# A change to a kernel

A Trainium2 kernel in Tile for eight cores. Each change is traced through the code before it is run; then its result is given, and at the end why.

## The inputs

From the reference program:

~~~python
kernel_name = 'mk_sandwich_d1_jaxref_r4_e464f4'
def setup_float32(seed: int=0):
    np.random.seed(seed)
    _w = jnp.asarray
    def _L0_attn_setup():
        import jax, jax.numpy as jnp
        import numpy as np
        EPS = 1e-06
        N_HEADS = 16
        def _stable_softmax(x):
            x_max = jax.lax.stop_gradient(jnp.max(x, axis=-1, keepdims=True))
            exp_x = jnp.exp(jnp.clip(x - x_max, -50.0, 50.0))
            return exp_x / (jnp.sum(exp_x, axis=-1, keepdims=True) + EPS)
        key = jax.random.key(0)
        k1, k2, k3 = jax.random.split(key, 3)
        B, S, D = (2, 512, 256)
        x = jax.random.normal(k1, (B, S, D), dtype=jnp.float32)
        Wqkv = jax.random.normal(k2, (3 * D, D), dtype=jnp.float32) * 0.02
        Wout = jax.random.normal(k3, (D, D), dtype=jnp.float32) * (0.02 / np.sqrt(2))
        return {'x': x, 'Wqkv': Wqkv, 'Wout': Wout}
    _L0_attn_in = _L0_attn_setup()
    def _L0_ffn_setup():
        import jax, jax.numpy as jnp
        import numpy as np
        D_IN, D_HID = (256, 1024)
        def _ternary(key, shape):
            return jax.random.randint(key, shape, -1, 2).astype(jnp.float32)
        def _tlin(x, w, s):
            return jnp.einsum('bsi,oi->bso', x, w) * s
        key = jax.random.key(0)
        ks = jax.random.split(key, 12)
        inv = lambda fan: 1.0 / np.sqrt(fan).astype(np.float32)
        return {'x': jax.random.normal(ks[0], (4, 512, D_IN), dtype=jnp.float32), 'w1_w': _ternary(ks[1], (D_HID, D_IN)), 'w1_s': jax.random.uniform(ks[2], (D_HID,), dtype=jnp.float32) * inv(D_IN), 'w2_w': _ternary(ks[3], (D_HID, D_IN)), 'w2_s': jax.random.uniform(ks[4], (D_HID,), dtype=jnp.float32) * inv(D_IN), 'h1_w': _ternary(ks[5], (D_HID, D_HID)), 'h1_s': jax.random.uniform(ks[6], (D_HID,), dtype=jnp.float32) * inv(D_HID), 'h2_w': _ternary(ks[7], (D_HID, D_HID)), 'h2_s': jax.random.uniform(ks[8], (D_HID,), dtype=jnp.float32) * inv(D_HID), 'w3_w': _ternary(ks[9], (D_IN, D_HID)), 'w3_s': jax.random.uniform(ks[10], (D_IN,), dtype=jnp.float32) * inv(D_HID)}
    _L0_ffn_in = _L0_ffn_setup()
    _d = {'L0_attn_x': _L0_attn_in['x'], 'L0_attn_Wqkv': _L0_attn_in['Wqkv'], 'L0_attn_Wout': _L0_attn_in['Wout'], 'L0_ffn_w1_w': _L0_ffn_in['w1_w'], 'L0_ffn_w1_s': _L0_ffn_in['w1_s'], 'L0_ffn_w2_w': _L0_ffn_in['w2_w'], 'L0_ffn_w2_s': _L0_ffn_in['w2_s'], 'L0_ffn_h1_w': _L0_ffn_in['h1_w'], 'L0_ffn_h1_s': _L0_ffn_in['h1_s'], 'L0_ffn_h2_w': _L0_ffn_in['h2_w'], 'L0_ffn_h2_s': _L0_ffn_in['h2_s'], 'L0_ffn_w3_w': _L0_ffn_in['w3_w'], 'L0_ffn_w3_s': _L0_ffn_in['w3_s']}
    _x0 = _d['L0_attn_x']
    _d['L0_attn_x'] = jax.random.normal(jax.random.fold_in(jax.random.key(0), 1), (4, 1024, 256), dtype=_x0.dtype)
    del _x0
    return _d
def setup_inputs():
    return {k: jnp.asarray(v).astype(jnp.bfloat16) for k, v in setup_float32(0).items()}
~~~

## The kernel

This version passes the check below.

~~~python
import concourse.bass as bass
import concourse.tile as tile
from concourse import mybir
BF = mybir.dt.bfloat16
F32 = mybir.dt.float32
ALU = mybir.AluOpType
ACT = mybir.ActivationFunctionType
PSUM = bass.MemoryType.PSUM
def input_shard_spec():
    return {"L0_attn_x": (("core_a", "core_b"), None, None)}
def kernel(tc, ins, outs):
    nc = tc.nc
    x = ins["L0_attn_x"]
    out = outs[0]
    import contextlib
    with contextlib.ExitStack() as es:
        cp = es.enter_context(tc.tile_pool(name="const", bufs=1))
        wk = es.enter_context(tc.tile_pool(name="work", bufs=2))
        pp = es.enter_context(tc.tile_pool(name="pt", bufs=4))
        ps_s = es.enter_context(tc.tile_pool(name="ps_s", bufs=2, space=PSUM))
        ps_av = es.enter_context(tc.tile_pool(name="ps_av", bufs=1, space=PSUM))
        ps_m = es.enter_context(tc.tile_pool(name="ps_m", bufs=3, space=PSUM))
        body(tc, nc, ins, out, x, cp, wk, pp, ps_s, ps_av, ps_m)
def body(tc, nc, ins, out, x, cp, wk, pp, ps_s, ps_av, ps_m):
    pid = nc.sync.partition_id()
    half = pid % 2
    xs = cp.tile([128, 8, 256], BF, name="xs")
    xf = x[0, :, :]
    own = nc.sync.snap(half * 512)
    oth = nc.sync.snap(512 - half * 512)
    nc.sync.dma_start(out=xs[:, 0:4, :], in_=xf[bass.ds(own, 512), :].rearrange("(t p) d -> p t d", p=128))
    nc.sync.dma_start(out=xs[:, 4:8, :], in_=xf[bass.ds(oth, 512), :].rearrange("(t p) d -> p t d", p=128))
    def wT(name, rows, cols):
        t = cp.tile([128, cols // 128, rows], BF, name=name + "T")
        nc.sync.dma_start_transpose(out=t[:], in_=ins[name][:, :])
        return t
    wqkvT = wT("L0_attn_Wqkv", 768, 256)
    woT = wT("L0_attn_Wout", 256, 256)
    w1T = wT("L0_ffn_w1_w", 1024, 256)
    w2T = wT("L0_ffn_w2_w", 1024, 256)
    h1T = wT("L0_ffn_h1_w", 1024, 1024)
    h2T = wT("L0_ffn_h2_w", 1024, 1024)
    w3T = wT("L0_ffn_w3_w", 256, 1024)
    srow = cp.tile([32, 128], BF, name="srow")
    for i, n in enumerate(["w1_s", "w2_s", "h1_s", "h2_s"]):
        nc.scalar.dma_start(out=srow[i * 8:(i + 1) * 8, :], in_=ins["L0_ffn_" + n][:].rearrange("(m p) -> m p", p=128))
    w3s = cp.tile([128, 256], BF, name="w3s")
    nc.scalar.dma_start(out=w3s[:], in_=ins["L0_ffn_w3_s"][:].unsqueeze(0).to_broadcast([128, 256]))
    ident = cp.tile([128, 128], BF, name="ident")
    nc.gpsimd.memset(ident[:], 1.0)
    nc.gpsimd.affine_select(out=ident[:], in_=ident[:], compare_op=ALU.is_equal, fill=0.0, base=0, pattern=[[-1, 128]], channel_multiplier=1)
    msk = cp.tile([128, 2, 4], F32, name="msk")
    nc.gpsimd.memset(msk[:], 1.0)
    nc.gpsimd.affine_select(out=msk[:], in_=msk[:], compare_op=ALU.is_ge, fill=0.0, base=0, pattern=[[-64, 2], [-16, 4]], channel_multiplier=1)
    nc.gpsimd.affine_select(out=msk[:], in_=msk[:], compare_op=ALU.is_ge, fill=0.0, base=15, pattern=[[64, 2], [16, 4]], channel_multiplier=-1)
    m4 = cp.tile([128, 4], F32, name="m4")
    nc.gpsimd.tensor_tensor(out=m4[:], in0=msk[:, 0, :], in1=msk[:, 1, :], op=ALU.add)
    mhalf = cp.tile([128, 8], F32, name="mhalf")
    nc.gpsimd.memset(mhalf[:], -0.5)
    def rstd_of(mv, n, tag):
        ve = wk.tile([128, n], F32, name="ve" + tag)
        nc.gpsimd.tensor_scalar(out=ve[:], in0=mv[:, :, 1], scalar1=1e-5, scalar2=None, op0=ALU.add)
        r = wk.tile([128, n], F32, name="r" + tag)
        nc.gpsimd.tensor_tensor(out=r[:], in0=ve[:], in1=mhalf[:, 0:n], op=ALU.pow)
        return r
    mv1 = cp.tile([128, 8, 2], F32, name="mv1")
    for t in range(8):
        st = wk.tile([128, 6], F32, name="st")
        nc.vector.bn_stats(out=st[:], in_=xs[:, t, :])
        nc.vector.bn_aggr(out=mv1[:, t, :], in_=st[:])
    xT = cp.tile([128, 2, 1024], BF, name="xT")
    for hf in range(2):
        r1 = rstd_of(mv1[:, hf * 4:(hf + 1) * 4, :], 4, "1")
        pT = ps_m.tile([128, 2, 512], BF, name="pm")
        for i in range(4):
            t = hf * 4 + i
            xn = wk.tile([128, 256], BF, name="xn")
            nc.vector.tensor_scalar(out=xn[:], in0=xs[:, t, :], scalar1=mv1[:, t, 0:1], scalar2=r1[:, i:i + 1], op0=ALU.subtract, op1=ALU.mult)
            for d in range(2):
                nc.tensor.transpose(out=pT[:, d, i * 128:(i + 1) * 128], in_=xn[:, d * 128:(d + 1) * 128], identity=ident[:])
        nc.vector.tensor_copy(out=xT[:, :, hf * 512:(hf + 1) * 512], in_=pT[:])
    pS = ps_m.tile([128, 32], BF, name="pm")
    nc.tensor.transpose(out=pS[:], in_=srow[:], identity=ident[0:32, 0:32])
    sc = cp.tile([128, 4, 8], F32, name="sc")
    nc.vector.tensor_copy(out=sc[:].rearrange("p a b -> p (a b)"), in_=pS[:])
    sc1h = cp.tile([128, 8], F32, name="sc1h")
    nc.gpsimd.tensor_scalar(out=sc1h[:], in0=sc[:, 0, :], scalar1=0.5, scalar2=None, op0=ALU.mult)
    s12 = cp.tile([128, 8], F32, name="s12")
    nc.gpsimd.tensor_tensor(out=s12[:], in0=sc1h[:], in1=sc[:, 1, :], op=ALU.mult)
    KT = [cp.tile([128, 1024], BF, name=f"KT{g}") for g in range(2)]
    Qm = [cp.tile([128, 4, 4, 128], BF, name=f"Qm{g}") for g in range(2)]
    V = cp.tile([128, 8, 16, 17], BF, name="V")
    nc.gpsimd.memset(V[:, :, :, 16:17], 1.0)
    for g in range(2):
        pq = ps_m.tile([128, 512], F32, name="pm")
        for d in range(2):
            nc.tensor.matmul(pq[:], lhsT=wqkvT[:, d, g * 128:(g + 1) * 128], rhs=xT[:, d, 0:512], start=d == 0, stop=d == 1)
        qt = wk.tile([128, 512], BF, name="qt")
        nc.vector.tensor_copy(out=qt[:], in_=pq[:])
        for j in range(4):
            nc.vector.tensor_scalar(out=Qm[g][:, :, j, :], in0=qt[:].rearrange("p (b q) -> p b q", q=128), scalar1=m4[:, j:j + 1], scalar2=None, op0=ALU.mult)
        for hf in range(2):
            pk = ps_m.tile([128, 512], F32, name="pm")
            for d in range(2):
                nc.tensor.matmul(pk[:], lhsT=wqkvT[:, d, 256 + g * 128:256 + (g + 1) * 128], rhs=xT[:, d, hf * 512:(hf + 1) * 512], start=d == 0, stop=d == 1)
            nc.vector.tensor_copy(out=KT[g][:, hf * 512:(hf + 1) * 512], in_=pk[:])
    for t in range(8):
        pv = ps_m.tile([128, 256], F32, name="pm")
        for d in range(2):
            nc.tensor.matmul(pv[:], lhsT=xT[:, d, t * 128:(t + 1) * 128], rhs=wqkvT[:, d, 512:768], start=d == 0, stop=d == 1)
        nc.vector.tensor_copy(out=V[:, t, :, 0:16], in_=pv[:].rearrange("p (h d) -> p h d", d=16))
    fin = cp.tile([128, 4, 256], BF, name="fin")
    def attention(b):
        av = ps_av.tile([128, 16, 17], F32, name="av")
        for kt in range(8):
            for g in range(2):
                s = ps_s.tile([128, 8, 128], F32, name="s")
                for r in range(2):
                    nc.tensor.matmul(s[:, r * 4:(r + 1) * 4, :], lhsT=KT[g][r * 64:(r + 1) * 64, kt * 128:(kt + 1) * 128],
                                     rhs=Qm[g][r * 64:(r + 1) * 64, b, :, :], start=True, stop=True)
                P = pp.tile([128, 8, 128], BF, name="P")
                nc.scalar.activation(out=P[:], in_=s[:], func=ACT.Exp, scale=0.25)
                for h in range(8):
                    H = g * 8 + h
                    nc.tensor.matmul(av[:, H, :], lhsT=P[:, h, :], rhs=V[:, kt, H, :], start=(kt == 0 and g == 0 and h == 0),
                                     stop=(kt == 7 and g == 1 and h == 7), skip_group_check=True)
        return av
    def post(b, av):
        den = wk.tile([128, 16], F32, name="den")
        nc.vector.tensor_scalar(out=den[:], in0=av[:, :, 16], scalar1=1e-6, scalar2=None, op0=ALU.add)
        rden = wk.tile([128, 16], F32, name="rden")
        nc.vector.reciprocal(out=rden[:], in_=den[:])
        o = wk.tile([128, 16, 16], BF, name="o")
        nc.vector.tensor_tensor(out=o[:], in0=av[:, :, 0:16], in1=rden[:].unsqueeze(2).to_broadcast([128, 16, 16]), op=ALU.mult)
        pT = ps_m.tile([128, 2, 128], BF, name="pm")
        of = o[:].rearrange("p h d -> p (h d)")
        for d in range(2):
            nc.tensor.transpose(out=pT[:, d, :], in_=of[:, d * 128:(d + 1) * 128], identity=ident[:])
        oT = wk.tile([128, 2, 128], BF, name="oT")
        nc.vector.tensor_copy(out=oT[:], in_=pT[:])
        pa = ps_m.tile([128, 256], F32, name="pm")
        for d in range(2):
            nc.tensor.matmul(pa[:], lhsT=oT[:, d, :], rhs=woT[:, d, :], start=d == 0, stop=d == 1)
        st = wk.tile([128, 6], F32, name="st2")
        mv = wk.tile([128, 1, 2], F32, name="mv2")
        nc.vector.bn_stats(out=st[:], in_=pa[:])
        nc.vector.bn_aggr(out=mv[:, 0, :], in_=st[:])
        r = rstd_of(mv, 1, "2")
        t = wk.tile([128, 256], F32, name="t2")
        nc.vector.tensor_scalar(out=t[:], in0=pa[:], scalar1=mv[:, 0, 0:1], scalar2=r[:, 0:1], op0=ALU.subtract, op1=ALU.mult)
        x1 = wk.tile([128, 256], F32, name="x1")
        nc.vector.tensor_tensor(out=x1[:], in0=t[:], in1=xs[:, b, :], op=ALU.add)
        st = wk.tile([128, 6], F32, name="st3")
        mv = wk.tile([128, 1, 2], F32, name="mv3")
        nc.vector.bn_stats(out=st[:], in_=x1[:])
        nc.vector.bn_aggr(out=mv[:, 0, :], in_=st[:])
        r = rstd_of(mv, 1, "3")
        xn = wk.tile([128, 256], BF, name="xn3")
        nc.vector.tensor_scalar(out=xn[:], in0=x1[:], scalar1=mv[:, 0, 0:1], scalar2=r[:, 0:1], op0=ALU.subtract, op1=ALU.mult)
        pT = ps_m.tile([128, 2, 128], BF, name="pm")
        for d in range(2):
            nc.tensor.transpose(out=pT[:, d, :], in_=xn[:, d * 128:(d + 1) * 128], identity=ident[:])
        x1T = wk.tile([128, 2, 128], BF, name="x1T")
        nc.vector.tensor_copy(out=x1T[:], in_=pT[:])
        return x1, x1T
    def ffn(b, x1, x1T):
        hT = wk.tile([128, 8, 128], BF, name="hT")
        for mh in range(4):
            p1 = ps_m.tile([128, 2, 2, 128], F32, name="pm")
            for w, W in enumerate((w1T, w2T)):
                for mi in range(2):
                    m = mh * 2 + mi
                    for d in range(2):
                        nc.tensor.matmul(p1[:, w, mi, :], lhsT=W[:, d, m * 128:(m + 1) * 128], rhs=x1T[:, d, :], start=d == 0, stop=d == 1)
            t = wk.tile([128, 2, 128], F32, name="tanh")
            for mi in range(2):
                m = mh * 2 + mi
                nc.scalar.activation(out=t[:, mi, :], in_=p1[:, 0, mi, :], func=ACT.Tanh, scale=sc1h[:, m:m + 1])
            u = wk.tile([128, 2, 128], F32, name="u")
            nc.vector.scalar_tensor_tensor(out=u[:], in0=t[:], scalar=1.0, in1=p1[:, 0, :, :], op0=ALU.add, op1=ALU.mult)
            for mi in range(2):
                m = mh * 2 + mi
                nc.vector.scalar_tensor_tensor(out=hT[:, m, :], in0=p1[:, 1, mi, :], scalar=s12[:, m:m + 1], in1=u[:, mi, :], op0=ALU.mult, op1=ALU.mult)
        cur = hT
        for li, W in enumerate((h1T, h2T)):
            nxt = wk.tile([128, 8, 128], BF, name=f"g{li}")
            for mh in range(2):
                p = ps_m.tile([128, 4, 128], F32, name="pm")
                for mi in range(4):
                    m = mh * 4 + mi
                    for k in range(8):
                        nc.tensor.matmul(p[:, mi, :], lhsT=W[:, k, m * 128:(m + 1) * 128], rhs=cur[:, k, :], start=k == 0, stop=k == 7)
                for mi in range(4):
                    m = mh * 4 + mi
                    nc.scalar.activation(out=nxt[:, m, :], in_=p[:, mi, :], func=ACT.Gelu, scale=sc[:, 2 + li, m:m + 1])
            cur = nxt
        py = ps_m.tile([128, 256], F32, name="pm")
        for k in range(8):
            nc.tensor.matmul(py[:], lhsT=cur[:, k, :], rhs=w3T[:, k, :], start=k == 0, stop=k == 7)
        y = wk.tile([128, 256], F32, name="y")
        nc.vector.tensor_tensor(out=y[:], in0=py[:], in1=w3s[:], op=ALU.mult)
        st = wk.tile([128, 6], F32, name="st4")
        mv = wk.tile([128, 1, 2], F32, name="mv4")
        nc.vector.bn_stats(out=st[:], in_=y[:])
        nc.vector.bn_aggr(out=mv[:, 0, :], in_=st[:])
        r = rstd_of(mv, 1, "4")
        t = wk.tile([128, 256], F32, name="t4")
        nc.vector.tensor_scalar(out=t[:], in0=y[:], scalar1=mv[:, 0, 0:1], scalar2=r[:, 0:1], op0=ALU.subtract, op1=ALU.mult)
        nc.vector.tensor_tensor(out=fin[:, b, :], in0=t[:], in1=x1[:], op=ALU.add)
    for b in range(4):
        av = attention(b)
        x1, x1T = post(b, av)
        ffn(b, x1, x1T)
    every = cp.tile([128, 8, 1024], BF, name="every")
    with tc.collective(replica_groups=[list(range(8))], shared_outs=[every[:]], sems=1) as cc:
        (recv,) = cc.sems
        inc = cc.remote_dma_broadcast_einops(every[:], fin[:].rearrange("p b d -> p (b d)"), remote_sem=recv, repeat="R p f -> S p R f")
        cc.wait_inc(recv, inc, acquire=[every[:]])
    o4 = out[:, :, :].flatten_outer_dims().rearrange("(r b p) d -> p r b d", p=128, b=4)
    for r in range(8):
        eng = nc.sync if r % 2 == 0 else nc.scalar
        eng.dma_start(out=o4[:, r, :, :], in_=every[:, r, :].rearrange("p (b d) -> p b d", d=256))
~~~

## The check

Each version is built for the chip and then run in the instruction-level simulator with its race detector on. The run must end, and the outputs must be finite and agree with the reference within bounds. A version can fail by a data race, a semaphore race, a deadlock, NaN or inf, wrong values, a read of memory that it has not written, or a refusal by the build. The simulator fills memory that was never written with NaN and refuses most reads of bytes that still belong to an earlier tile. Tile gives a tile its slot at its first write; tiles of one tag take their slots in the order in which the code first writes them, while other ready work may be reordered; a deadlock over slots is found when the kernel is built. The race detector takes semaphore waits and drains, with what follows from them, as order. Queue order serves between TensorE's matmuls and transposes, except in the row-tile case below; on another engine it does not order a compute instruction's write after an earlier compute instruction's read, whatever the distance. It also counts as data races, when nothing orders them, two engines on one PSUM bank and 32-partition quadrant, reads included; two matmuls from different row tiles of one tiling mode into one bank and quadrant; and two Pool instructions in which different Q7 cores both read or both write the same 16 partitions, the cores being counted from each operand's start partition. A wait on an engine's compute instruction covers its earlier compute instructions. Most reads of SBUF or PSUM bytes last written under another tensor's name are refused, padding included.

## Change 1, to the kernel above

~~~diff
--- before.py
+++ after.py
@@ -1,3 +1,4 @@
+import contextlib
 import concourse.bass as bass
 import concourse.tile as tile
 from concourse import mybir
@@ -6,217 +7,318 @@
 ALU = mybir.AluOpType
 ACT = mybir.ActivationFunctionType
 PSUM = bass.MemoryType.PSUM
+ET = mybir.EngineType
 def input_shard_spec():
     return {"L0_attn_x": (("core_a", "core_b"), None, None)}
 def kernel(tc, ins, outs):
-    nc = tc.nc
-    x = ins["L0_attn_x"]
-    out = outs[0]
-    import contextlib
     with contextlib.ExitStack() as es:
-        cp = es.enter_context(tc.tile_pool(name="const", bufs=1))
-        wk = es.enter_context(tc.tile_pool(name="work", bufs=2))
-        pp = es.enter_context(tc.tile_pool(name="pt", bufs=4))
-        ps_s = es.enter_context(tc.tile_pool(name="ps_s", bufs=2, space=PSUM))
-        ps_av = es.enter_context(tc.tile_pool(name="ps_av", bufs=1, space=PSUM))
-        ps_m = es.enter_context(tc.tile_pool(name="ps_m", bufs=3, space=PSUM))
-        body(tc, nc, ins, out, x, cp, wk, pp, ps_s, ps_av, ps_m)
-def body(tc, nc, ins, out, x, cp, wk, pp, ps_s, ps_av, ps_m):
-    pid = nc.sync.partition_id()
-    half = pid % 2
-    xs = cp.tile([128, 8, 256], BF, name="xs")
-    xf = x[0, :, :]
-    own = nc.sync.snap(half * 512)
-    oth = nc.sync.snap(512 - half * 512)
-    nc.sync.dma_start(out=xs[:, 0:4, :], in_=xf[bass.ds(own, 512), :].rearrange("(t p) d -> p t d", p=128))
-    nc.sync.dma_start(out=xs[:, 4:8, :], in_=xf[bass.ds(oth, 512), :].rearrange("(t p) d -> p t d", p=128))
-    def wT(name, rows, cols):
-        t = cp.tile([128, cols // 128, rows], BF, name=name + "T")
-        nc.sync.dma_start_transpose(out=t[:], in_=ins[name][:, :])
-        return t
-    wqkvT = wT("L0_attn_Wqkv", 768, 256)
-    woT = wT("L0_attn_Wout", 256, 256)
-    w1T = wT("L0_ffn_w1_w", 1024, 256)
-    w2T = wT("L0_ffn_w2_w", 1024, 256)
-    h1T = wT("L0_ffn_h1_w", 1024, 1024)
-    h2T = wT("L0_ffn_h2_w", 1024, 1024)
-    w3T = wT("L0_ffn_w3_w", 256, 1024)
-    srow = cp.tile([32, 128], BF, name="srow")
-    for i, n in enumerate(["w1_s", "w2_s", "h1_s", "h2_s"]):
-        nc.scalar.dma_start(out=srow[i * 8:(i + 1) * 8, :], in_=ins["L0_ffn_" + n][:].rearrange("(m p) -> m p", p=128))
-    w3s = cp.tile([128, 256], BF, name="w3s")
-    nc.scalar.dma_start(out=w3s[:], in_=ins["L0_ffn_w3_s"][:].unsqueeze(0).to_broadcast([128, 256]))
-    ident = cp.tile([128, 128], BF, name="ident")
-    nc.gpsimd.memset(ident[:], 1.0)
-    nc.gpsimd.affine_select(out=ident[:], in_=ident[:], compare_op=ALU.is_equal, fill=0.0, base=0, pattern=[[-1, 128]], channel_multiplier=1)
-    msk = cp.tile([128, 2, 4], F32, name="msk")
-    nc.gpsimd.memset(msk[:], 1.0)
-    nc.gpsimd.affine_select(out=msk[:], in_=msk[:], compare_op=ALU.is_ge, fill=0.0, base=0, pattern=[[-64, 2], [-16, 4]], channel_multiplier=1)
-    nc.gpsimd.affine_select(out=msk[:], in_=msk[:], compare_op=ALU.is_ge, fill=0.0, base=15, pattern=[[64, 2], [16, 4]], channel_multiplier=-1)
-    m4 = cp.tile([128, 4], F32, name="m4")
-    nc.gpsimd.tensor_tensor(out=m4[:], in0=msk[:, 0, :], in1=msk[:, 1, :], op=ALU.add)
-    mhalf = cp.tile([128, 8], F32, name="mhalf")
-    nc.gpsimd.memset(mhalf[:], -0.5)
-    def rstd_of(mv, n, tag):
-        ve = wk.tile([128, n], F32, name="ve" + tag)
-        nc.gpsimd.tensor_scalar(out=ve[:], in0=mv[:, :, 1], scalar1=1e-5, scalar2=None, op0=ALU.add)
-        r = wk.tile([128, n], F32, name="r" + tag)
-        nc.gpsimd.tensor_tensor(out=r[:], in0=ve[:], in1=mhalf[:, 0:n], op=ALU.pow)
-        return r
-    mv1 = cp.tile([128, 8, 2], F32, name="mv1")
-    for t in range(8):
-        st = wk.tile([128, 6], F32, name="st")
-        nc.vector.bn_stats(out=st[:], in_=xs[:, t, :])
-        nc.vector.bn_aggr(out=mv1[:, t, :], in_=st[:])
-    xT = cp.tile([128, 2, 1024], BF, name="xT")
-    for hf in range(2):
-        r1 = rstd_of(mv1[:, hf * 4:(hf + 1) * 4, :], 4, "1")
-        pT = ps_m.tile([128, 2, 512], BF, name="pm")
-        for i in range(4):
-            t = hf * 4 + i
-            xn = wk.tile([128, 256], BF, name="xn")
-            nc.vector.tensor_scalar(out=xn[:], in0=xs[:, t, :], scalar1=mv1[:, t, 0:1], scalar2=r1[:, i:i + 1], op0=ALU.subtract, op1=ALU.mult)
+        Kernel(tc, ins, outs[0], es).run()
+class Kernel:
+    def __init__(self, tc, ins, out, es):
+        self.tc, self.nc, self.ins, self.out = tc, tc.nc, ins, out
+        pool = lambda **k: es.enter_context(tc.tile_pool(**k))
+        self.cp = pool(name="const", bufs=1)
+        self.wk = pool(name="work", bufs=2)
+        self.pp = pool(name="pt", bufs=3)
+        self.ps_s = pool(name="ps_s", bufs=2, space=PSUM)
+        self.ps_av = pool(name="ps_av", bufs=1, space=PSUM)
+        self.ps_m = pool(name="ps_m", bufs=2, space=PSUM)
+        self.ps_p = pool(name="ps_p", bufs=1, space=PSUM)
+    def run(self):
+        self.loads()
+        self.consts()
+        self.project()
+        self.main()
+        self.gather()
+    def loads(self):
+        nc, cp, ins = self.nc, self.cp, self.ins
+        x = ins["L0_attn_x"][0, :, :]
+        self.xs = xs = cp.tile([128, 8, 256], BF, name="xs")
+        for eng, first in ((nc.sync, True), (nc.scalar, False)):
+            half = eng.partition_id() % 2
+            off = eng.snap(half * 512 if first else 512 - half * 512)
+            t = 0 if first else 4
+            eng.dma_start(out=xs[:, t:t + 4, :], in_=x[bass.ds(off, 512), :].rearrange("(t p) d -> p t d", p=128))
+        def wT(name, rows, cols):
+            t = cp.tile([128, cols // 128, rows], BF, name=name + "T")
+            nc.sync.dma_start_transpose(out=t[:], in_=ins[name][:, :])
+            return t
+        self.wqkvT = wT("L0_attn_Wqkv", 768, 256)
+        self.woT = wT("L0_attn_Wout", 256, 256)
+        self.raw = {}
+        for n, r, c in (("w1", 1024, 256), ("w2", 1024, 256), ("h1", 1024, 1024), ("h2", 1024, 1024), ("w3", 256, 1024)):
+            self.raw[n] = wT(f"L0_ffn_{n}_w", r, c)
+        self.sb = {}
+        for n, w in (("w1", 1024), ("w2", 1024), ("h1", 1024), ("h2", 1024), ("w3", 256)):
+            t = cp.tile([128, w], BF, name="sb_" + n)
+            nc.scalar.dma_start(out=t[:], in_=ins[f"L0_ffn_{n}_s"][:].unsqueeze(0).to_broadcast([128, w]))
+            self.sb[n] = t
+    def consts(self):
+        nc, cp = self.nc, self.cp
+        self.ident = ident = cp.tile([128, 128], BF, name="ident")
+        nc.gpsimd.memset(ident[:], 1.0)
+        nc.gpsimd.affine_select(out=ident[:], in_=ident[:], compare_op=ALU.is_equal, fill=0.0, base=0, pattern=[[-1, 128]], channel_multiplier=1)
+        msk = cp.tile([128, 4, 2], F32, name="msk")
+        nc.gpsimd.memset(msk[:], 1.0)
+        nc.gpsimd.affine_select(out=msk[:], in_=msk[:], compare_op=ALU.is_ge, fill=0.0, base=0, pattern=[[-32, 4], [-16, 2]], channel_multiplier=1)
+        nc.gpsimd.affine_select(out=msk[:], in_=msk[:], compare_op=ALU.is_ge, fill=0.0, base=15, pattern=[[32, 4], [16, 2]], channel_multiplier=-1)
+        self.m2 = m2 = cp.tile([128, 2], F32, name="m2")
+        nc.gpsimd.tensor_tensor(out=msk[:, 0:2, :], in0=msk[:, 0:2, :], in1=msk[:, 2:4, :], op=ALU.add)
+        nc.gpsimd.tensor_tensor(out=m2[:], in0=msk[:, 0, :], in1=msk[:, 1, :], op=ALU.add)
+        self.mhalf = cp.tile([128, 1], F32, name="mhalf")
+        nc.gpsimd.memset(self.mhalf[:], -0.5)
+        self.eps = cp.tile([128, 1], F32, name="eps")
+        nc.gpsimd.memset(self.eps[:], 1e-5)
+    def project(self):
+        nc, cp, wk, ps = self.nc, self.cp, self.wk, self.ps_m
+        xs, W = self.xs, self.wqkvT
+        self.KT = KT = [cp.tile([128, 1024], BF, name=f"KT{g}") for g in range(2)]
+        self.Qm = Qm = [cp.tile([128, 4, 2, 128], BF, name=f"Qm{g}") for g in range(2)]
+        self.V = V = cp.tile([128, 8, 16, 17], BF, name="V")
+        nc.gpsimd.memset(V[:, :, :, 16:17], 1.0)
+        xT = [cp.tile([128, 2, 512], BF, name=f"xT{h}") for h in range(2)]
+        self.xT = xT
+        def ln(hf):
+            mv = cp.tile([128, 4, 2], F32, name=f"mv1{hf}")
+            for i in range(4):
+                st = wk.tile([128, 6], F32, name="st")
+                nc.vector.bn_stats(out=st[:], in_=xs[:, hf * 4 + i, :])
+                nc.vector.bn_aggr(out=mv[:, i, :], in_=st[:])
+            sd = wk.tile([128, 4], F32, name="sd")
+            nc.scalar.activation(out=sd[:], in_=mv[:, :, 1], func=ACT.Sqrt, bias=self.eps[:])
+            r = wk.tile([128, 4], F32, name="r1")
+            nc.vector.reciprocal(out=r[:], in_=sd[:])
+            nb = wk.tile([128, 4], F32, name="nb")
+            nc.vector.scalar_tensor_tensor(out=nb[:], in0=mv[:, :, 0], scalar=-1.0, in1=r[:], op0=ALU.mult, op1=ALU.mult)
+            pT = ps.tile([128, 2, 512], BF, name="pm")
+            for i in range(4):
+                t = hf * 4 + i
+                xn = wk.tile([128, 256], BF, name="xn", bufs=4)
+                if i % 2 == 0:
+                    nc.vector.tensor_scalar(out=xn[:], in0=xs[:, t, :], scalar1=r[:, i:i + 1], scalar2=nb[:, i:i + 1], op0=ALU.mult, op1=ALU.add)
+                else:
+                    nc.scalar.activation(out=xn[:], in_=xs[:, t, :], func=ACT.Identity, scale=r[:, i:i + 1], bias=nb[:, i:i + 1])
+                for d in range(2):
+                    nc.tensor.transpose(out=pT[:, d, i * 128:(i + 1) * 128], in_=xn[:, d * 128:(d + 1) * 128], identity=self.ident[:])
+            if hf == 0:
+                nc.vector.tensor_copy(out=xT[hf][:, 0, :], in_=pT[:, 0, :])
+                nc.scalar.copy(out=xT[hf][:, 1, :], in_=pT[:, 1, :])
+            else:
+                nc.vector.tensor_copy(out=xT[hf][:], in_=pT[:])
+        def kproj(g, hf, eng):
+            pk = ps.tile([128, 512], F32, name="pm")
             for d in range(2):
-                nc.tensor.transpose(out=pT[:, d, i * 128:(i + 1) * 128], in_=xn[:, d * 128:(d + 1) * 128], identity=ident[:])
-        nc.vector.tensor_copy(out=xT[:, :, hf * 512:(hf + 1) * 512], in_=pT[:])
-    pS = ps_m.tile([128, 32], BF, name="pm")
-    nc.tensor.transpose(out=pS[:], in_=srow[:], identity=ident[0:32, 0:32])
-    sc = cp.tile([128, 4, 8], F32, name="sc")
-    nc.vector.tensor_copy(out=sc[:].rearrange("p a b -> p (a b)"), in_=pS[:])
-    sc1h = cp.tile([128, 8], F32, name="sc1h")
-    nc.gpsimd.tensor_scalar(out=sc1h[:], in0=sc[:, 0, :], scalar1=0.5, scalar2=None, op0=ALU.mult)
-    s12 = cp.tile([128, 8], F32, name="s12")
-    nc.gpsimd.tensor_tensor(out=s12[:], in0=sc1h[:], in1=sc[:, 1, :], op=ALU.mult)
-    KT = [cp.tile([128, 1024], BF, name=f"KT{g}") for g in range(2)]
-    Qm = [cp.tile([128, 4, 4, 128], BF, name=f"Qm{g}") for g in range(2)]
-    V = cp.tile([128, 8, 16, 17], BF, name="V")
-    nc.gpsimd.memset(V[:, :, :, 16:17], 1.0)
-    for g in range(2):
-        pq = ps_m.tile([128, 512], F32, name="pm")
-        for d in range(2):
-            nc.tensor.matmul(pq[:], lhsT=wqkvT[:, d, g * 128:(g + 1) * 128], rhs=xT[:, d, 0:512], start=d == 0, stop=d == 1)
-        qt = wk.tile([128, 512], BF, name="qt")
-        nc.vector.tensor_copy(out=qt[:], in_=pq[:])
-        for j in range(4):
-            nc.vector.tensor_scalar(out=Qm[g][:, :, j, :], in0=qt[:].rearrange("p (b q) -> p b q", q=128), scalar1=m4[:, j:j + 1], scalar2=None, op0=ALU.mult)
-        for hf in range(2):
-            pk = ps_m.tile([128, 512], F32, name="pm")
+                nc.tensor.matmul(pk[:], lhsT=W[:, d, 256 + g * 128:256 + (g + 1) * 128], rhs=xT[hf][:, d, :], start=d == 0, stop=d == 1)
+            o = KT[g][:, hf * 512:(hf + 1) * 512]
+            if eng is nc.scalar:
+                nc.scalar.copy(out=o, in_=pk[:])
+            else:
+                nc.vector.tensor_copy(out=o, in_=pk[:])
+        def qproj(g):
+            pq = ps.tile([128, 4, 128], F32, name="pm")
             for d in range(2):
-                nc.tensor.matmul(pk[:], lhsT=wqkvT[:, d, 256 + g * 128:256 + (g + 1) * 128], rhs=xT[:, d, hf * 512:(hf + 1) * 512], start=d == 0, stop=d == 1)
-            nc.vector.tensor_copy(out=KT[g][:, hf * 512:(hf + 1) * 512], in_=pk[:])
-    for t in range(8):
-        pv = ps_m.tile([128, 256], F32, name="pm")
-        for d in range(2):
-            nc.tensor.matmul(pv[:], lhsT=xT[:, d, t * 128:(t + 1) * 128], rhs=wqkvT[:, d, 512:768], start=d == 0, stop=d == 1)
-        nc.vector.tensor_copy(out=V[:, t, :, 0:16], in_=pv[:].rearrange("p (h d) -> p h d", d=16))
-    fin = cp.tile([128, 4, 256], BF, name="fin")
-    def attention(b):
-        av = ps_av.tile([128, 16, 17], F32, name="av")
-        for kt in range(8):
-            for g in range(2):
-                s = ps_s.tile([128, 8, 128], F32, name="s")
-                for r in range(2):
-                    nc.tensor.matmul(s[:, r * 4:(r + 1) * 4, :], lhsT=KT[g][r * 64:(r + 1) * 64, kt * 128:(kt + 1) * 128],
-                                     rhs=Qm[g][r * 64:(r + 1) * 64, b, :, :], start=True, stop=True)
-                P = pp.tile([128, 8, 128], BF, name="P")
-                nc.scalar.activation(out=P[:], in_=s[:], func=ACT.Exp, scale=0.25)
-                for h in range(8):
-                    H = g * 8 + h
-                    nc.tensor.matmul(av[:, H, :], lhsT=P[:, h, :], rhs=V[:, kt, H, :], start=(kt == 0 and g == 0 and h == 0),
-                                     stop=(kt == 7 and g == 1 and h == 7), skip_group_check=True)
-        return av
-    def post(b, av):
+                nc.tensor.matmul(pq[:], lhsT=W[:, d, g * 128:(g + 1) * 128], rhs=xT[0][:, d, :], start=d == 0, stop=d == 1)
+            for i in range(2):
+                nc.vector.tensor_scalar(out=Qm[g][:, :, i, :], in0=pq[:], scalar1=self.m2[:, i:i + 1], scalar2=None, op0=ALU.mult)
+        def vproj(t):
+            pv = ps.tile([128, 2, 16, 16], F32, name="pm")
+            for i in range(2):
+                for d in range(2):
+                    nc.tensor.matmul(pv[:, i, :, :], lhsT=xT[t // 4][:, d, (t + i) % 4 * 128:((t + i) % 4 + 1) * 128], rhs=W[:, d, 512:768], start=d == 0, stop=d == 1)
+            nc.vector.tensor_copy(out=V[:, t:t + 2, :, 0:16], in_=pv[:])
+        ln(0)
+        for g in range(2):
+            kproj(g, 0, nc.scalar)
+            qproj(g)
+        vproj(0)
+        vproj(2)
+        ln(1)
+        for g in range(2):
+            kproj(g, 1, nc.vector)
+        vproj(4)
+        vproj(6)
+        for n, rows, eng in (("w1", 1024, nc.vector), ("w2", 1024, nc.vector), ("h1", 1024, nc.gpsimd), ("h2", 1024, nc.gpsimd), ("w3", 256, nc.vector)):
+            t = self.raw[n]
+            for k in range(t.shape[1]):
+                eng.tensor_tensor(out=t[:, k, :], in0=t[:, k, :], in1=self.sb[n][:], op=ALU.mult)
+    def s_unit(self, u):
+        nc = self.nc
+        cs = self.units[u]
+        n = len(cs)
+        s = self.ps_s.tile([128, n, 512], F32, name=f"s{n}")
+        for g in range(2):
+            for i, (b, kt, j) in enumerate(cs):
+                nc.tensor.matmul(s[:, i, g * 256:(g + 1) * 256], lhsT=self.KT[g][32 * j:32 * j + 32, kt * 128:(kt + 1) * 128],
+                                 rhs=self.Qm[g][32 * j:32 * j + 32, b, :, :], start=True, stop=True)
+        return s
+    def exp_unit(self, u, s):
+        n = len(self.units[u])
+        P = self.pp.tile([128, n, 2, 2, 128], BF, name=f"P{n}")
+        self.nc.scalar.activation(out=P[:].rearrange("p a b c d -> p (a b c d)"), in_=s[:].rearrange("p a b -> p (a b)"), func=ACT.Exp, scale=0.25)
+        return P
+    def av_combo(self, P, i, b, kt, j):
+        nc = self.nc
+        if kt == 0 and j == 0:
+            self.av = self.ps_av.tile([128, 16, 17], F32, name="av")
+        for g in range(2):
+            for h in range(2):
+                H = g * 8 + 2 * j + h
+                nc.tensor.matmul(self.av[:, H, :], lhsT=P[:, i, g, h, :], rhs=self.V[:, kt, H, :], start=(kt == 0 and j == 0 and g == 0 and h == 0),
+                                 stop=(kt == 7 and j == 3 and g == 1 and h == 1), skip_group_check=True)
+    def ln_stats(self, src, tag):
+        nc, wk = self.nc, self.wk
+        st = wk.tile([128, 6], F32, name="st" + tag)
+        mv = wk.tile([128, 2], F32, name="mv" + tag)
+        nc.vector.bn_stats(out=st[:], in_=src)
+        nc.vector.bn_aggr(out=mv[:], in_=st[:])
+        ve = wk.tile([128, 1], F32, name="ve" + tag)
+        nc.vector.tensor_scalar(out=ve[:], in0=mv[:, 1:2], scalar1=1e-5, scalar2=None, op0=ALU.add)
+        r = wk.tile([128, 1], F32, name="r" + tag)
+        nc.gpsimd.tensor_tensor(out=r[:], in0=ve[:], in1=self.mhalf[:], op=ALU.pow)
+        return mv[:, 0:1], r[:]
+    def post(self, b, av):
+        nc, wk, ps = self.nc, self.wk, self.ps_p
         den = wk.tile([128, 16], F32, name="den")
         nc.vector.tensor_scalar(out=den[:], in0=av[:, :, 16], scalar1=1e-6, scalar2=None, op0=ALU.add)
         rden = wk.tile([128, 16], F32, name="rden")
         nc.vector.reciprocal(out=rden[:], in_=den[:])
         o = wk.tile([128, 16, 16], BF, name="o")
         nc.vector.tensor_tensor(out=o[:], in0=av[:, :, 0:16], in1=rden[:].unsqueeze(2).to_broadcast([128, 16, 16]), op=ALU.mult)
-        pT = ps_m.tile([128, 2, 128], BF, name="pm")
+        yield
+        pT = ps.tile([128, 2, 128], BF, name="pp")
         of = o[:].rearrange("p h d -> p (h d)")
         for d in range(2):
-            nc.tensor.transpose(out=pT[:, d, :], in_=of[:, d * 128:(d + 1) * 128], identity=ident[:])
+            nc.tensor.transpose(out=pT[:, d, :], in_=of[:, d * 128:(d + 1) * 128], identity=self.ident[:])
         oT = wk.tile([128, 2, 128], BF, name="oT")
         nc.vector.tensor_copy(out=oT[:], in_=pT[:])
-        pa = ps_m.tile([128, 256], F32, name="pm")
+        yield
+        pa = ps.tile([128, 256], F32, name="pp")
         for d in range(2):
-            nc.tensor.matmul(pa[:], lhsT=oT[:, d, :], rhs=woT[:, d, :], start=d == 0, stop=d == 1)
-        st = wk.tile([128, 6], F32, name="st2")
-        mv = wk.tile([128, 1, 2], F32, name="mv2")
-        nc.vector.bn_stats(out=st[:], in_=pa[:])
-        nc.vector.bn_aggr(out=mv[:, 0, :], in_=st[:])
-        r = rstd_of(mv, 1, "2")
+            nc.tensor.matmul(pa[:], lhsT=oT[:, d, :], rhs=self.woT[:, d, :], start=d == 0, stop=d == 1)
+        mu, r = self.ln_stats(pa[:], "2")
         t = wk.tile([128, 256], F32, name="t2")
-        nc.vector.tensor_scalar(out=t[:], in0=pa[:], scalar1=mv[:, 0, 0:1], scalar2=r[:, 0:1], op0=ALU.subtract, op1=ALU.mult)
-        x1 = wk.tile([128, 256], F32, name="x1")
-        nc.vector.tensor_tensor(out=x1[:], in0=t[:], in1=xs[:, b, :], op=ALU.add)
-        st = wk.tile([128, 6], F32, name="st3")
-        mv = wk.tile([128, 1, 2], F32, name="mv3")
-        nc.vector.bn_stats(out=st[:], in_=x1[:])
-        nc.vector.bn_aggr(out=mv[:, 0, :], in_=st[:])
-        r = rstd_of(mv, 1, "3")
+        nc.vector.tensor_scalar(out=t[:], in0=pa[:], scalar1=mu, scalar2=r, op0=ALU.subtract, op1=ALU.mult)
+        x1 = wk.tile([128, 256], F32, name="x1", bufs=3)
+        nc.vector.tensor_tensor(out=x1[:], in0=t[:], in1=self.xs[:, b, :], op=ALU.add)
+        mu, r = self.ln_stats(x1[:], "3")
         xn = wk.tile([128, 256], BF, name="xn3")
-        nc.vector.tensor_scalar(out=xn[:], in0=x1[:], scalar1=mv[:, 0, 0:1], scalar2=r[:, 0:1], op0=ALU.subtract, op1=ALU.mult)
-        pT = ps_m.tile([128, 2, 128], BF, name="pm")
+        nc.vector.tensor_scalar(out=xn[:], in0=x1[:], scalar1=mu, scalar2=r, op0=ALU.subtract, op1=ALU.mult)
+        yield
+        yield
+        pT = ps.tile([128, 2, 128], BF, name="pp")
         for d in range(2):
-            nc.tensor.transpose(out=pT[:, d, :], in_=xn[:, d * 128:(d + 1) * 128], identity=ident[:])
-        x1T = wk.tile([128, 2, 128], BF, name="x1T")
+            nc.tensor.transpose(out=pT[:, d, :], in_=xn[:, d * 128:(d + 1) * 128], identity=self.ident[:])
+        x1T = wk.tile([128, 2, 128], BF, name="x1T", bufs=3)
         nc.vector.tensor_copy(out=x1T[:], in_=pT[:])
-        return x1, x1T
-    def ffn(b, x1, x1T):
+        self.ready.append((b, x1, x1T))
+    def ffn(self, b, x1, x1T):
+        nc, wk, ps = self.nc, self.wk, self.ps_m
+        R = self.raw
         hT = wk.tile([128, 8, 128], BF, name="hT")
-        for mh in range(4):
-            p1 = ps_m.tile([128, 2, 2, 128], F32, name="pm")
-            for w, W in enumerate((w1T, w2T)):
-                for mi in range(2):
-                    m = mh * 2 + mi
-                    for d in range(2):
-                        nc.tensor.matmul(p1[:, w, mi, :], lhsT=W[:, d, m * 128:(m + 1) * 128], rhs=x1T[:, d, :], start=d == 0, stop=d == 1)
+        def act1(p1, q):
             t = wk.tile([128, 2, 128], F32, name="tanh")
-            for mi in range(2):
-                m = mh * 2 + mi
-                nc.scalar.activation(out=t[:, mi, :], in_=p1[:, 0, mi, :], func=ACT.Tanh, scale=sc1h[:, m:m + 1])
+            nc.scalar.activation(out=t[:], in_=p1[:, 0, :, :], func=ACT.Tanh, scale=0.5)
             u = wk.tile([128, 2, 128], F32, name="u")
             nc.vector.scalar_tensor_tensor(out=u[:], in0=t[:], scalar=1.0, in1=p1[:, 0, :, :], op0=ALU.add, op1=ALU.mult)
-            for mi in range(2):
-                m = mh * 2 + mi
-                nc.vector.scalar_tensor_tensor(out=hT[:, m, :], in0=p1[:, 1, mi, :], scalar=s12[:, m:m + 1], in1=u[:, mi, :], op0=ALU.mult, op1=ALU.mult)
+            nc.vector.scalar_tensor_tensor(out=hT[:, 2 * q:2 * q + 2, :], in0=u[:], scalar=0.5, in1=p1[:, 1, :, :], op0=ALU.mult, op1=ALU.mult)
+        prev = None
+        for q in range(4):
+            p1 = ps.tile([128, 2, 2, 128], F32, name="pm")
+            for w, Wt in enumerate((R["w1"], R["w2"])):
+                for mi in range(2):
+                    m = q * 2 + mi
+                    for d in range(2):
+                        nc.tensor.matmul(p1[:, w, mi, :], lhsT=Wt[:, d, m * 128:(m + 1) * 128], rhs=x1T[:, d, :], start=d == 0, stop=d == 1)
+            if prev is not None:
+                act1(*prev)
+            prev = (p1, q)
+            yield 530
+        act1(*prev)
+        yield 300
         cur = hT
-        for li, W in enumerate((h1T, h2T)):
+        for li, Wt in enumerate((R["h1"], R["h2"])):
             nxt = wk.tile([128, 8, 128], BF, name=f"g{li}")
+            banks = []
             for mh in range(2):
-                p = ps_m.tile([128, 4, 128], F32, name="pm")
+                p = ps.tile([128, 4, 128], F32, name="pm")
+                banks.append(p)
                 for mi in range(4):
                     m = mh * 4 + mi
                     for k in range(8):
-                        nc.tensor.matmul(p[:, mi, :], lhsT=W[:, k, m * 128:(m + 1) * 128], rhs=cur[:, k, :], start=k == 0, stop=k == 7)
-                for mi in range(4):
-                    m = mh * 4 + mi
-                    nc.scalar.activation(out=nxt[:, m, :], in_=p[:, mi, :], func=ACT.Gelu, scale=sc[:, 2 + li, m:m + 1])
+                        nc.tensor.matmul(p[:, mi, :], lhsT=Wt[:, k, m * 128:(m + 1) * 128], rhs=cur[:, k, :], start=k == 0, stop=k == 7)
+                    yield 530
+            yield 10000
+            for mh in range(2):
+                nc.scalar.activation(out=nxt[:, mh * 4:(mh + 1) * 4, :], in_=banks[mh][:], func=ACT.Gelu)
+            yield 10000
             cur = nxt
-        py = ps_m.tile([128, 256], F32, name="pm")
+        py = ps.tile([128, 256], F32, name="pm")
         for k in range(8):
-            nc.tensor.matmul(py[:], lhsT=cur[:, k, :], rhs=w3T[:, k, :], start=k == 0, stop=k == 7)
-        y = wk.tile([128, 256], F32, name="y")
-        nc.vector.tensor_tensor(out=y[:], in0=py[:], in1=w3s[:], op=ALU.mult)
-        st = wk.tile([128, 6], F32, name="st4")
-        mv = wk.tile([128, 1, 2], F32, name="mv4")
-        nc.vector.bn_stats(out=st[:], in_=y[:])
-        nc.vector.bn_aggr(out=mv[:, 0, :], in_=st[:])
-        r = rstd_of(mv, 1, "4")
+            nc.tensor.matmul(py[:], lhsT=cur[:, k, :], rhs=R["w3"][:, k, :], start=k == 0, stop=k == 7)
+        mu, r = self.ln_stats(py[:], "4")
         t = wk.tile([128, 256], F32, name="t4")
-        nc.vector.tensor_scalar(out=t[:], in0=y[:], scalar1=mv[:, 0, 0:1], scalar2=r[:, 0:1], op0=ALU.subtract, op1=ALU.mult)
-        nc.vector.tensor_tensor(out=fin[:, b, :], in0=t[:], in1=x1[:], op=ALU.add)
-    for b in range(4):
-        av = attention(b)
-        x1, x1T = post(b, av)
-        ffn(b, x1, x1T)
-    every = cp.tile([128, 8, 1024], BF, name="every")
-    with tc.collective(replica_groups=[list(range(8))], shared_outs=[every[:]], sems=1) as cc:
-        (recv,) = cc.sems
-        inc = cc.remote_dma_broadcast_einops(every[:], fin[:].rearrange("p b d -> p (b d)"), remote_sem=recv, repeat="R p f -> S p R f")
-        cc.wait_inc(recv, inc, acquire=[every[:]])
-    o4 = out[:, :, :].flatten_outer_dims().rearrange("(r b p) d -> p r b d", p=128, b=4)
-    for r in range(8):
-        eng = nc.sync if r % 2 == 0 else nc.scalar
-        eng.dma_start(out=o4[:, r, :, :], in_=every[:, r, :].rearrange("p (b d) -> p b d", d=256))
+        nc.vector.tensor_scalar(out=t[:], in0=py[:], scalar1=mu, scalar2=r, op0=ALU.subtract, op1=ALU.mult)
+        nc.vector.tensor_tensor(out=self.fin[:, b, :], in0=t[:], in1=x1[:], op=ALU.add)
+        yield 1060
+    def main(self):
+        tc = self.tc
+        self.fin = self.cp.tile([128, 4, 256], BF, name="fin")
+        combos = [(b, kt, j) for b in range(4) for kt in range(8) for j in range(4)]
+        self.units, i = [], 0
+        while i < len(combos):
+            n = 2
+            self.units.append(combos[i:i + n])
+            i += n
+        self.ready, posts, worker = [], [], None
+        pend = []
+        QUOTA = 1000
+        def work(quota):
+            nonlocal worker
+            used = 0
+            while used < quota:
+                if worker is None:
+                    if not self.ready:
+                        return
+                    worker = self.ffn(*self.ready.pop(0))
+                c = next(worker, None)
+                if c is None:
+                    worker = None
+                else:
+                    used += c
+        with tc.manual_schedule(engines={ET.PE, ET.Activation}):
+            n = len(self.units)
+            s = {0: self.s_unit(0)}
+            for u in range(n):
+                if u + 1 < n:
+                    s[u + 1] = self.s_unit(u + 1)
+                P = self.exp_unit(u, s.pop(u))
+                posts = [p for p in posts if next(p, 0) != 0]
+                todo, pend = pend, [(P, i, *c) for i, c in enumerate(self.units[u])]
+                for k, item in enumerate(todo):
+                    self.av_combo(*item)
+                    if item[3] == 7 and item[4] == 3:
+                        posts.append(self.post(item[2], self.av))
+                        next(posts[-1])
+                        pend = todo[k + 1:] + pend
+                        break
+                work(QUOTA)
+            while pend or posts or self.ready or worker:
+                for item in pend:
+                    self.av_combo(*item)
+                    if item[3] == 7 and item[4] == 3:
+                        posts.append(self.post(item[2], self.av))
+                pend = []
+                posts = [p for p in posts if next(p, 0) != 0]
+                work(QUOTA)
+    def gather(self):
+        tc, nc = self.tc, self.nc
+        fin = self.fin
+        every = self.cp.tile([128, 8, 1024], BF, name="every")
+        with tc.collective(replica_groups=[list(range(8))], shared_outs=[every[:]], sems=1) as cc:
+            (recv,) = cc.sems
+            inc = cc.remote_dma_broadcast_einops(every[:], fin[:].rearrange("p b d -> p (b d)"), remote_sem=recv, repeat="R p f -> S p R f")
+            cc.wait_inc(recv, inc, acquire=[every[:]])
+        o4 = self.out[:, :, :].flatten_outer_dims().rearrange("(r b p) d -> p r b d", p=128, b=4)
+        for r in range(8):
+            eng = nc.sync if r % 2 == 0 else nc.scalar
+            eng.dma_start(out=o4[:, r, :, :], in_=every[:, r, :].rearrange("p (b d) -> p b d", d=256))
~~~

### Trace

**Step 1. The diff, in order.**
- Imports, `ET`, and a class replacing closures. Pools: `pt` bufs 3, `ps_s` 2, `ps_av` 1, `ps_m` 2, new `ps_p` 1.
- `loads`: the second half of `xs` now comes through `nc.scalar`, and five `sb_*` broadcast tiles replace `srow` and `w3s`.
- `consts`: `msk` is [128,4,2], `m2` [128,2], `mhalf` [128,1], and `eps` is new.
- `project`: `xT` is split in two, LN goes through Sqrt and reciprocal, `Qm` is [128,4,2,128], V is projected in pairs, and the weights are scaled in place.
- `s_unit`, `exp_unit`, `av_combo`: K=32 row tiles, two per unit, tags `s2` and `P2`.
- `ln_stats`; `post` and `ffn`: generators; banks `pp` and `pm`.
- `main`: manual order on PE and Activation. `gather` is unchanged.

**Step 2. PSUM space.** `s2` is 2·512·4 = 4096 bytes, two banks, times 2 bufs = 4. `av` is 16·17·4 = 1088 bytes, one bank. `pm` has at most 2048 bytes, 2 bufs = 2 banks. `pp` is 1. The sum is exactly 8. SBUF: the 16 KiB tiles are h1T, h2T and `every`; the rest of the constants add about 45 KiB. The total is far below 208 KiB.

**Step 3. Loads.** Rows `half*512` go to tiles 0..3 and `512 - half*512` to tiles 4..7, as before. Every transpose stays on `nc.sync`, so there is one transposing stream; the Trainium skill's "DMA: Bandwidth & Descriptors" makes two such streams in flight together hazardous. Each `sb_*` is fully written by its own broadcast.

**Step 4. Mask.** The two selects leave 1 where 32a+16i <= p <= 32a+16i+15. The in-place add gives `msk[:,0]` = planes 0+2 and `msk[:,1]` = planes 1+3; `m2` adds these. So m2[p,i] is 1 exactly when (p mod 32)//16 == i. Partition 50 has 50 mod 32 = 18, hence i=1. Head H = g*8 + 2j + h lies on rows 32j+16h of group g, which is what `av_combo` uses. For j=3, h=1, rows 112..127 give head 7 of the group.

**Step 5. LN in `project`.** `sd` = sqrt(var+eps), `r` its reciprocal, `nb` = (-mu)·r, and xn = x·r + nb. `eps` is memset before its read. `xn` has 4 buffers. For hf=0, DVE and ACT both read the one-bank `pT`. Do they collide? Both accesses belong to one tile, and Tile serializes two engines on one bank of a tensor.

**Step 6. Projections.** `pv[:, i, :, :]` is 256 columns, and two together fill one bank. The second group's start clears bits only after the first group is complete, so data stays. For t=6: `xT[1]`, blocks 2 and 3, into V[6:8]. Shapes of `V[:, t:t+2, :, 0:16]` and `pv` agree at [128,2,16,16]. The matmul output [128,16,16] meets a flat 256-column rhs, and `s[:, i, ...]` is flat 256 against rhs [32,2,128]. Element counts agree. Whether the builder insists on equal dimensions is not on the printed lines, so some risk remains. `qproj` reads PSUM once per `tensor_scalar`, and the broadcast scalar is in SBUF.

**Step 7. Weight scaling.** `t[:, k, :]` holds transposed weights with output channel along the free axis, matching `sb[n]`. The weights are -1, 0 or 1, so the bf16 product is exact. w3 is scaled before its matmul and hence before LN, equivalent to the old order. The Pool instructions all begin at partition 0 and cover 128, so each core keeps its own partitions.

**Step 8. Row tiles in one bank?** Unit 0 is (0,0,0),(0,0,1): bank 0 gets row tile 0 for g=0 and g=1, bank 1 gets row tile 1. Unit 1 uses row tiles 2 and 3 in the other slot. Unit 33 again has j=2,3. Within a bank the two writes share one row tile and disjoint 1 KiB halves. Reusing a slot for u+2 requires exp(u) to have read both banks. That read waits for unit u's matmuls, so different row tiles never meet there. Each score start/stop pair is a single matmul, so clearing bits hurts nothing.

**Step 9. Attention order by hand.** u=0: s(0), s(1), exp(0), pend = 2 items. u=1: s(2) needs the slot of s(0), whose reader exp(0) is already in order; exp(1); then av with P(0). Three P slots suffice, since P(u-1) is consumed right after exp(u). At u=16 the items are (0,7,2),(0,7,3): the last has kt 7, j 3, `post(0)` begins and emits `den`, `rden`, `o`. k is 1, so `todo[2:]` is empty and nothing is dropped. At u=17 item (1,0,0) makes a new `av`, waiting only on those DVE reads. The single start flag is on H=0, the first matmul there; other heads find clear bits and overwrite, then accumulate over kt.

**Step 10. Post.** After u=16, nexts at 17 (`pT`, `oT`), 18 (`pa` through `xn3`), 19 nothing, 20 (`pT`, `x1T`, ready). Each `pp` tile's readers are emitted before the next `pp` writer, so one buffer cannot cycle. `next(p, 0) != 0` keeps a yield of None and drops the exhausted one. `item[2]` is b.

**Step 11. FFN slots.** q=0 and q=1 take both `pm` slots; `act1` of q=0 is emitted after q=1's matmuls and before q=2's. After q=3, `act1(*prev)` frees the last. Each hidden layer takes two, both Gelus follow, then the next layer starts. `py` comes last. Is there any writer ahead of a needed release in the fixed PE order? None found. Arithmetic: (tanh(a/2)+1)·a·0.5·b is SiLU(a)·b; each `scalar_tensor_tensor` has only one PSUM tensor input.

**Step 12. Backlog.** With quota 1000, an ffn takes about 15 units: two for the first four yields, one carrying 300 with two more, three finishing layer 0, two for the 10000 yields, and so on. A new post is ready every 16. `x1` and `x1T` with 3 buffers therefore hold. The tail loop processes unit 63's items, drives post(3) to its end and then the ffn; `worker` becomes None and the loop ends. All four `fin[:, b, :]` are written before `gather`.

**Step 13. Weighing.** No race, slot cycle, unwritten read or algebra fault was found. The riskiest new access is the K=32 score matmul from four row tiles, closed by `s[:, i, g * 256:(g + 1) * 256]`, where i fixes both bank and row tile. What remains is the build's view of the differing matmul shapes and of `manual_schedule`. The forecast is a pass.

Verdict before the run: it passes the check (chance of passing: 80 in 100).

### Result

The version passed the check.

## Why change 1 passed

A near version deadlocked:

~~~text
concourse.bass_interp.DeadlockException: Deadlock detected!
Tile pm_1063 (needed by I-1064, InstMatmult from kernel.py::196) is waiting for a slot of tag 'pm' (without tag= or offset=, a tile's tag is its name) of pool 'ps_m' (bufs=2); all of that tag's slots are held by pm_1039, pm_958.
If the tiles on a line above must be live at the same time, raise bufs= for their tag or give some of them another tag.
Core 0, ins I-1065, InstMatmult from kernel.py::196 deadlocked waiting for instruction I-1064, InstMatmult from kernel.py::196 to start in instruction I-1065
[cut]
~~~

From that version to this one:

~~~diff
--- before.py
+++ after.py
@@ -21,7 +21,8 @@
         self.wk = pool(name="work", bufs=2)
         self.pp = pool(name="pt", bufs=3)
-        self.ps_s = pool(name="ps_s", bufs=1, space=PSUM)
+        self.ps_s = pool(name="ps_s", bufs=2, space=PSUM)
         self.ps_av = pool(name="ps_av", bufs=1, space=PSUM)
         self.ps_m = pool(name="ps_m", bufs=2, space=PSUM)
+        self.ps_p = pool(name="ps_p", bufs=1, space=PSUM)
     def run(self):
         self.loads()
@@ -177,5 +178,5 @@
         return mv[:, 0:1], r[:]
     def post(self, b, av):
-        nc, wk, ps = self.nc, self.wk, self.ps_m
+        nc, wk, ps = self.nc, self.wk, self.ps_p
         den = wk.tile([128, 16], F32, name="den")
         nc.vector.tensor_scalar(out=den[:], in0=av[:, :, 16], scalar1=1e-6, scalar2=None, op0=ALU.add)
@@ -185,5 +186,5 @@
         nc.vector.tensor_tensor(out=o[:], in0=av[:, :, 0:16], in1=rden[:].unsqueeze(2).to_broadcast([128, 16, 16]), op=ALU.mult)
         yield
-        pT = ps.tile([128, 2, 128], BF, name="pm")
+        pT = ps.tile([128, 2, 128], BF, name="pp")
         of = o[:].rearrange("p h d -> p (h d)")
         for d in range(2):
@@ -192,5 +193,5 @@
         nc.vector.tensor_copy(out=oT[:], in_=pT[:])
         yield
-        pa = ps.tile([128, 256], F32, name="pm")
+        pa = ps.tile([128, 256], F32, name="pp")
         for d in range(2):
             nc.tensor.matmul(pa[:], lhsT=oT[:, d, :], rhs=self.woT[:, d, :], start=d == 0, stop=d == 1)
@@ -205,5 +206,5 @@
         yield
         yield
-        pT = ps.tile([128, 2, 128], BF, name="pm")
+        pT = ps.tile([128, 2, 128], BF, name="pp")
         for d in range(2):
             nc.tensor.transpose(out=pT[:, d, :], in_=xn[:, d * 128:(d + 1) * 128], identity=self.ident[:])
@@ -266,10 +267,10 @@
         self.units, i = [], 0
         while i < len(combos):
-            n = 3 if len(self.units) % 2 == 0 else 2
+            n = 2
             self.units.append(combos[i:i + n])
             i += n
         self.ready, posts, worker = [], [], None
         pend = []
-        QUOTA = 1060
+        QUOTA = 1000
         def work(quota):
             nonlocal worker
~~~

The easiest place to break is `pm`. `ffn` writes both hidden-layer banks and emits their Gelus only after the `yield 10000`, while `post` runs between those yields in the manual PE and Activation order. Traced by hand: `ffn(0)` runs from u=20, has both layer-1 banks written by u=31, and emits their Gelus in the `work` call of u=33. At u=33 the step of `post(1)` that writes `pT` comes before that call. With `name="pm"` it would want a third slot of two ahead of the Gelus that free them; those Gelus need nothing that stands behind it in the fixed order, so this would be a wait and not a cycle. Here `ps = self.ps_p` with `name="pp"` gives `post` its own bank, and each `pp` tile's readers are emitted before the next `pp` writer.

The near version left `post` on `self.ps_m`. Its message has pm_1063 waiting for tag 'pm' (bufs=2) with pm_1039 and pm_958 holding the slots. The hunk that starts at line 192 of the near version puts line 196 on `nc.tensor.matmul(pa[:], ...)`, so the waiting tile is `pa`. With its units of 3 and 2 and `QUOTA = 1060`, `post(1)` writes `pa` at u=28. There `ffn(0)` holds both layer-1 `banks`, whose Gelus come only at u=30, so these are the two holders. The rule is in the message: all slots of the tag held, and in the code the release comes later and needs work that stands behind the waiting write in the fixed order. Space follows from `n = 2`: 4 + 1 + 2 + 1 = 8 banks, against 3 + 2 + 1 + 2 = 8 before.

On a chip. No chip run of this version is shown, and a pass in the simulator leaves that open.

The trace in hindsight. Steps 10 and 11 decided it: `pp` readers precede the next `pp` writer, and `pm` has no writer ahead of its release. Recounted: 8 PSUM banks, 15 `work` calls per `ffn`, a `post` every 16 units, and post steps at 17, 18, 19 and 20 all agree with the code. The trace never set a `post` step against the moment when `ffn` holds both `pm` banks; u=33 is that moment. The open doubts of steps 6 and 13, the builder's view of the differing matmul shapes and of `manual_schedule`, are settled for build and simulator; they had rested on lines not printed.

To carry over. When generators are interleaved in a manually fixed engine order, find each yield at which one holds every slot of a tag, and check that no other generator writes that tag before the releasing reads are emitted.
